# A change to a kernel

A Trainium2 kernel in Tile. Each change is traced through the code before it is run; then its result is given, and at the end why.

## The inputs

The reference program's inputs, by name, type and shape:

~~~text
x: float32 [128, 32, 128]
itok_B_0_8: int32 [128]
itok_B_0_2: int32 [128]
L0_cond_W1: float32 [10, 128, 32]
L0_cond_b1: float32 [10, 32]
L0_cond_W2: float32 [10, 32, 128]
L0_cond_b2: float32 [10, 128]
L0_cond_gamma: float32 [10, 128]
L0_cond_beta: float32 [10, 128]
L0_ffn_w_gate: float32 [512, 128]
L0_ffn_w_up: float32 [512, 128]
L0_ffn_w_down: float32 [128, 512]
L1_cond_wi: float32 [5, 128, 512]
L1_cond_wo: float32 [5, 512, 128]
L1_cond_swi: float32 [2, 128, 512]
L1_cond_swo: float32 [2, 512, 128]
L1_cond_g1: float32 [384, 128]
L1_cond_g2: float32 [128, 3]
L1_ffn_ln1_g: float32 [128]
L1_ffn_ln1_b: float32 [128]
L1_ffn_w_qkv: float32 [128, 384]
L1_ffn_b_qkv: float32 [384]
L1_ffn_w_o: float32 [128, 128]
L1_ffn_b_o: float32 [128]
L1_ffn_ln2_g: float32 [128]
L1_ffn_ln2_b: float32 [128]
L1_ffn_gate_w: float32 [128, 8]
L1_ffn_gate_b: float32 [8]
L1_ffn_W1: float32 [8, 128, 512]
L1_ffn_b1: float32 [8, 512]
L1_ffn_W2: float32 [8, 512, 128]
L1_ffn_b2: float32 [8, 128]
~~~

## The kernel

This version passes the check below.

~~~python
from contextlib import ExitStack, nullcontext
import concourse.bass as bass
import concourse.tile as tile
from concourse import mybir
from concourse._compat import with_exitstack
F32 = mybir.dt.float32
BF16 = mybir.dt.bfloat16
I32 = mybir.dt.int32
U32 = mybir.dt.uint32
F32R = mybir.dt.float32r
AF = mybir.ActivationFunctionType
ALU = mybir.AluOpType
AX = mybir.AxisListType
P = 128
D = 128
F = 512
NB = 128
NTOK = 4096
NT = 35
GS = 4
NE = 8
CAPR = 4096 + 640
NBLK = 71
EVERY = 16
LABELS = None
ET = mybir.EngineType
MAN = [ET.Pool]
XR = 130
BIGI = 1000000
MAGIC = 12582912.0
EPS = 1e-5
C_ID = 0
C_TRI = 128
C_M32 = 256
C_BLK = 384
C_MB = 512
C_MH = 516
C_PM = 520
C_PD = 521
C_PI = 522
C_M16 = 524
C_I8 = 528
C_I35 = 536
C_T4 = 571
C_LANG = 608
C_I140 = 704
C_BO = 844
C_NM = 972
C_EB = 1100
C_I71 = 1108
C_N = 1180
def _const():
    import numpy as np
    c = np.zeros((P, C_N), np.float32)
    p = np.arange(P)
    c[:, C_ID : C_ID + P] = np.eye(P)
    c[:, C_TRI : C_TRI + P] = p[:, None] < p[None, :]
    c[:, C_M32 : C_M32 + P] = p[None, :] // 32
    c[:16, C_BLK : C_BLK + P] = (np.arange(16) % 4)[:, None] == (p // 32)[None, :]
    c[:, C_MB : C_MB + 4] = (p // 32)[:, None] == np.arange(4)[None, :]
    c[:, C_MH : C_MH + 4] = ((p // 8) % 4)[:, None] == np.arange(4)[None, :]
    c[:, C_PM] = p % 32
    c[:, C_PD] = p // 32
    c[:, C_PI] = p
    c[:16, C_M16 : C_M16 + 4] = (np.arange(16) // 4)[:, None] == np.arange(4)[None, :]
    c[:, C_I8 : C_I8 + 8] = np.arange(8)
    c[:, C_I35 : C_I35 + 35] = np.arange(35)
    c[:, C_T4 : C_T4 + 35] = 4 * np.arange(35)
    c[:, C_LANG : C_LANG + 96] = -1.0
    for s in (0, 32, 64):
        c[:, C_LANG + s : C_LANG + s + 10] = np.arange(10)
    c[:, C_I140 : C_I140 + 140] = np.arange(140)
    for s in (10, 42, 74):
        c[s, C_BO : C_BO + P] = 1.0
    c[:4, C_NM : C_NM + P] = np.where((p // 32)[None, :] == np.arange(4)[:, None], 0.0, -1e30)
    c[:, C_EB : C_EB + 8] = np.arange(8) * CAPR
    c[:, C_I71 : C_I71 + 71] = np.arange(71)
    return c
@with_exitstack
def kernel_body(
    ctx: ExitStack,
    tc: tile.TileContext,
    x: bass.AP,
    lang: bass.AP,
    typ: bass.AP,
    l0tab: bass.AP,
    biasr: bass.AP,
    wffn: bass.AP,
    wiwo: bass.AP,
    sw: bass.AP,
    g1p: bass.AP,
    wqkv: bass.AP,
    wo4: bass.AP,
    moew: bass.AP,
    misc: bass.AP,
    cst: bass.AP,
    out: bass.AP,
    dbg=None,
):
    nc = tc.nc
    pe, dve, act, pool, sp = nc.tensor, nc.vector, nc.scalar, nc.gpsimd, nc.sync
    ISQ = 1.0 / (8.0 ** 0.5)
    cp = ctx.enter_context(tc.tile_pool(name="cp", bufs=1))
    sm = ctx.enter_context(tc.tile_pool(name="sm", bufs=2))
    ph1 = ctx.enter_context(ExitStack())
    p1 = ph1.enter_context(tc.tile_pool(name="p1", bufs=1))
    p2 = ph1.enter_context(tc.tile_pool(name="p2", bufs=2))
    ps = ph1.enter_context(tc.tile_pool(name="ps", bufs=1, space=bass.MemoryType.PSUM))
    dp = ctx.enter_context(tc.tile_pool(name="dp", bufs=1, space=bass.MemoryType.DRAM))
    xs = dp.tile([NE * CAPR + P, XR], F32, name="xs")
    x2o = dp.tile([NTOK, D], F32, name="x2o")
    ybuf = dp.tile([2 * NTOK, D], F32, name="ybuf")
    uid = [0]
    PB = {"b": 3, "c": 2, "d": 2, "o": 1}
    def PS(tag="b", dt=F32):
        uid[0] += 1
        return ps.tile([P, 512 if dt == F32 else 1024], dt, tag=tag, name=f"ps{uid[0]}", bufs=PB[tag])
    def sb(pl, shape, dt=F32, tag=None, **kw):
        uid[0] += 1
        return pl.tile(shape, dt, tag=tag, name=f"{tag}_{uid[0]}", **kw)
    def mm(o, l, r, s=True, e=True):
        return pe.matmul(o, l, r, start=s, stop=e)
    def after(ins, prev):
        for q in prev:
            tc.add_manual_dep(
                ins.ins,
                q.ins.name,
                mybir.DependencyInfo(mybir.DependencyClass.Sync, mybir.DependencyReason.DATA),
                reason="scattered rows",
            )
    def disjoint(ins, prev):
        for q in prev:
            tc.declare_no_dep(ins.ins, q.ins, reason="disjoint rows")
    def behind(lst, k):
        return tc.issue_after(lst[-k].ins) if len(lst) >= k else nullcontext()
    wld = []
    c = cp.tile([P, C_N], F32, name="cst_sb")
    lab = cp.tile([P, 2], I32, name="lab")
    sp.dma_start(lab[:, 0:1], lang)
    sp.dma_start(lab[:, 1:2], typ)
    sp.dma_start(c, cst)
    wf = p1.tile([P, 3 * F], F32, name="wf", tag="pr")
    sp.dma_start(wf, wffn)
    bt = p1.tile([96, 384], F32, name="bt", tag="bt")
    pool.memset(bt, 0.0)
    for s in (0, 32, 64):
        sp.dma_start(bt[s : s + 11, :], biasr)
    mi = cp.tile([P, 26], F32, name="mi")
    sp.dma_start(mi, misc)
    wsi = p1.tile([P, 2 * F], F32, name="wsi", tag="hs")
    sp.dma_start(wsi, sw[:, 0 : 2 * F])
    wso = cp.tile([P, 2 * F], F32, name="wso")
    sp.dma_start(wso, sw[:, 2 * F : 4 * F])
    swh = cp.tile([P, 2 * F], F32R, name="swh")
    swl = cp.tile([P, 2 * F], F32R, name="swl")
    wg1 = cp.tile([P, 3 * D], F32, name="wg1")
    sp.dma_start(wg1, g1p)
    wq = cp.tile([P, 3 * D], F32, name="wq")
    sp.dma_start(wq, wqkv)
    wo = cp.tile([P, 4 * D], F32, name="wo")
    sp.dma_start(wo, wo4)
    BQ, BK, BV, G1, B1, G2, B2 = range(7)
    GW, GB, W2G = 7, 15, 23
    ident = c[:, C_ID : C_ID + P]
    identb = cp.tile([P, P], BF16, name="identb")
    dve.tensor_copy(identb, ident)
    trib = cp.tile([P, P], BF16, name="trib")
    dve.tensor_copy(trib, c[:, C_TRI : C_TRI + P])
    ones = cp.tile([P, P], F32, name="ones")
    pool.memset(ones, 1.0)
    onesb = cp.tile([P, P], BF16, name="onesb")
    pool.memset(onesb, 1.0)
    bob = cp.tile([96, P], BF16, name="bob")
    dve.tensor_copy(bob, c[0:96, C_BO : C_BO + P])
    nmb = cp.tile([4, P], BF16, name="nmb")
    dve.tensor_copy(nmb, c[0:4, C_NM : C_NM + P])
    blkb = cp.tile([4, P], BF16, name="blkb")
    dve.tensor_copy(blkb, c[0:4, C_BLK : C_BLK + P])
    mhalf = cp.tile([P, GS], F32, name="mhalf")
    pool.memset(mhalf, -0.5)
    ebase = cp.tile([P, GS], F32, name="ebase")
    pool.memset(ebase, 2.718281828459045)
    labf = cp.tile([P, 2], F32, name="labf")
    dve.tensor_copy(labf, lab)
    oht = cp.tile([P, 5], F32, name="oht")
    dve.tensor_scalar(oht, c[:, C_I8 : C_I8 + 5], labf[:, 1:2], None, ALU.is_equal)
    psa = PS()
    mm(psa[:, 0:5], c[:, C_TRI : C_TRI + P], oht)
    mm(psa[:, 8:13], ones, oht)
    pc = cp.tile([P, 5], F32, name="pc")
    dve.tensor_scalar(pc, psa[:, 8:13], 0.25, 0.375, ALU.mult, ALU.add)
    dve.tensor_scalar(pc, pc, MAGIC, None, ALU.add)
    dve.tensor_scalar(pc, pc, MAGIC, 4.0, ALU.subtract, ALU.mult)
    st5 = cp.tile([P, 6], F32, name="st5")
    dve.memset(st5[:, 0:1], 0.0)
    for e in range(5):
        dve.tensor_add(st5[:, e + 1 : e + 2], st5[:, e : e + 1], pc[:, e : e + 1])
    rk = cp.tile([P, 5], F32, name="rk")
    dve.tensor_add(rk, psa[:, 0:5], st5[:, 0:5])
    dve.tensor_mul(rk, rk, oht)
    pos = cp.tile([P, 4], F32, name="pos")
    dve.tensor_reduce(pos[:, 0:1], rk, AX.X, ALU.add)
    dve.tensor_scalar(pos[:, 1:2], pos[:, 0:1], 0.25, -0.375, ALU.mult, ALU.add)
    dve.tensor_scalar(pos[:, 1:2], pos[:, 1:2], MAGIC, None, ALU.add)
    dve.tensor_scalar(pos[:, 1:2], pos[:, 1:2], MAGIC, None, ALU.subtract)
    dve.scalar_tensor_tensor(pos[:, 2:3], pos[:, 1:2], -4.0, pos[:, 0:1], ALU.mult, ALU.add)
    selq = cp.tile([P, P], F32, name="selq")
    dve.tensor_scalar(selq, c[:, C_M32 : C_M32 + P], pos[:, 2:3], None, ALU.is_equal)
    et = cp.tile([P, 3, NT], F32, name="et")
    dve.tensor_scalar(et[:, 2, :], c[:, C_I35 : C_I35 + NT], pos[:, 1:2], None, ALU.is_equal)
    dve.tensor_scalar(et[:, 0, :], et[:, 2, :], c[:, C_PI : C_PI + 1], None, ALU.mult)
    dve.tensor_scalar(et[:, 1, :], et[:, 2, :], labf[:, 0:1], None, ALU.mult)
    psb = PS()
    mm(psb[:, 0 : 3 * NT], selq, et.rearrange("p a t -> p (a t)"))
    xif = cp.tile([P, NT], F32, name="xif")
    dve.tensor_scalar(xif, psb[:, 0:NT], 32.0, c[:, C_PM : C_PM + 1], ALU.mult, ALU.add)
    xidx = cp.tile([P, NT], I32, name="xidx")
    dve.tensor_copy(xidx, xif)
    widx = cp.tile([P, NT], I32, name="widx")
    dve.tensor_scalar(widx, psb[:, NT : 2 * NT], 32.0, c[:, C_PM : C_PM + 1], ALU.mult, ALU.add)
    valid = cp.tile([P, NT], F32, name="valid")
    dve.tensor_copy(valid, psb[:, 2 * NT : 3 * NT])
    inv = cp.tile([P, NT], F32, name="inv")
    dve.tensor_scalar(inv, valid, -float(BIGI), float(BIGI), ALU.mult, ALU.add)
    oidx = cp.tile([P, NT], I32, name="oidx")
    dve.tensor_add(oidx, xif, inv)
    te = cp.tile([P, NT], F32, name="te")
    dve.tensor_scalar(te, c[:, C_T4 : C_T4 + NT], st5[:, 1:2], None, ALU.is_ge)
    for e in range(2, 5):
        dve.scalar_tensor_tensor(te, c[:, C_T4 : C_T4 + NT], st5[:, e : e + 1], te, ALU.is_ge, ALU.add)
    tei = cp.tile([P, NT], I32, name="tei")
    dve.tensor_copy(tei, te)
    ohl = cp.tile([P, 96], F32, name="ohl")
    dve.tensor_scalar(ohl, c[:, C_LANG : C_LANG + 96], labf[:, 0:1], None, ALU.is_equal)
    pm = cp.tile([P, 4 * NT], F32, name="pm")
    dve.tensor_scalar(pm, c[:, C_I140 : C_I140 + 4 * NT], pos[:, 0:1], None, ALU.is_equal)
    psc = PS()
    mm(psc[0:96, 0 : 4 * NT], ohl, pm)
    ohs = cp.tile([96, 4 * NT], BF16, name="ohs")
    dve.tensor_copy(ohs, psc[0:96, 0 : 4 * NT])
    b3 = cp.tile([96, 384], BF16, name="b3")
    dve.tensor_copy(b3[0:32, :], bt[0:32, :])
    bh = p1.tile([96, 384], BF16, name="bh", tag="bh")
    for s in (32, 64):
        q = slice(s, s + 32)
        dve.tensor_copy(bh[q, :], bt[q, :])
        dve.tensor_sub(bt[q, :], bt[q, :], bh[q, :])
    dve.tensor_copy(b3[32:64, :], bt[32:64, :])
    dve.tensor_copy(bh[64:96, :], bt[64:96, :])
    dve.tensor_sub(b3[64:96, :], bt[64:96, :], bh[64:96, :])
    wt = cp.tile([P, 3 * F], BF16, name="wt")
    wm = cp.tile([P, 16], F32, name="wm")
    dve.tensor_reduce(wm[:, 0:3], wf.rearrange("p (a f) -> p a f", a=3), AX.X, ALU.add, apply_absolute_value=True)
    psd = PS()
    mm(psd[:, 0:3], ones, wm[:, 0:3])
    dve.tensor_scalar(wm[:, 3:6], psd[:, 0:3], 1.0 / (D * F), 1e-5, ALU.mult, ALU.max)
    dve.reciprocal(wm[:, 6:9], wm[:, 3:6])
    dve.tensor_scalar(wm[:, 9:12], wm[:, 3:6], 1.0 / 127.0, None, ALU.mult)
    for i in range(3):
        q = slice(i * F, (i + 1) * F)
        dve.tensor_scalar(wf[:, q], wf[:, q], wm[:, 6 + i : 7 + i], MAGIC, ALU.mult, ALU.add)
    dve.tensor_scalar(wf, wf, MAGIC, 1.0, ALU.subtract, ALU.min)
    dve.tensor_scalar(wt, wf, -1.0, None, ALU.max)
    act.copy(swh, wsi)
    dve.tensor_sub(swl, wsi, swh.bitcast(F32))
    bqm = cp.tile([P, 8], F32, name="bqm")
    dve.tensor_scalar(bqm[:, 0:4], c[:, C_MB : C_MB + 4], mi[:, BQ : BQ + 1], None, ALU.mult)
    dve.tensor_scalar(bqm[:, 4:8], c[:, C_MH : C_MH + 4], mi[:, BK : BK + 1], None, ALU.mult)
    def lnstats(src, n, tag):
        stt = sb(sm, [P, GS, 6], tag=tag + "s")
        mv = sb(sm, [P, GS, 2], tag=tag + "m")
        for j in range(n):
            dve.bn_stats(stt[:, j, :], src[:, j, :])
            dve.bn_aggr(mv[:, j, :], stt[:, j, :])
        r = sb(sm, [P, GS], tag=tag + "r")
        pool.tensor_scalar(r[:, 0:n], mv[:, 0:n, 1], EPS, 1.0, ALU.add, ALU.mult)
        pool.tensor_tensor(r[:, 0:n], r[:, 0:n], mhalf[:, 0:n], ALU.pow)
        return mv, r
    run = cp.tile([P, 1, 8], F32, name="run0")
    dve.tensor_copy(run[:, 0, :], c[:, C_EB : C_EB + 8])
    run = run[:, 0, :]
    xs_sc = []
    x2_sc = []
    fills = []
    zf = cp.tile([P, 4, XR], F32, name="zf")
    pool.memset(zf, 0.0)
    pool.memset(zf[:, :, XR - 1].bitcast(I32), BIGI)
    dmy = sp.dma_start(xs[NE * CAPR : NE * CAPR + P, :], zf[:, 0, :])
    NG = (NT + GS - 1) // GS
    st = {"run": run}
    def group(g):
        t0 = g * GS
        n = min(GS, NT - t0)
        N = n * P
        T = [slice(j * P, (j + 1) * P) for j in range(n)]
        xg = sb(p2, [P, GS, D], tag="xg")
        wg = sb(p2, [P, GS, 257], tag="wg")
        for j in range(n):
            t = t0 + j
            pool.indirect_dma_start(
                out=xg[:, j, :], out_offset=None, in_=x[:, :],
                in_offset=bass.IndirectOffsetOnAxis(ap=xidx[:, t : t + 1], axis=0),
            )
            if g and j % 2:
                yield
        for j in range(n):
            t = t0 + j
            pool.indirect_dma_start(
                out=wg[:, j, :], out_offset=None, in_=l0tab[:, :],
                in_offset=bass.IndirectOffsetOnAxis(ap=widx[:, t : t + 1], axis=0),
            )
            if g and j % 2:
                yield
        ohx = sb(p2, [96, F], BF16, tag="ohx")
        pool.tensor_scalar(
            ohx[:, 0:N].rearrange("p (s k) -> p s k", k=32),
            ohs[:, 4 * t0 : 4 * (t0 + n)].unsqueeze(2).to_broadcast([96, 4 * n, 32]),
            1.0, 0.0, ALU.mult, ALU.add,
        )
        yield
        yield
        pX = PS("b")
        for j in range(n):
            pe.transpose(pX[:, T[j]], xg[:, j, :], ident)
        xT = sb(p1, [P, F], tag="xT")
        act.copy(xT[:, 0:N], pX[:, 0:N])
        pW = PS("b")
        for j in range(n):
            pe.transpose(pW[:, T[j]], wg[:, j, 0:D], ident)
        w1T = sb(p1, [P, F], tag="w1T")
        act.copy(w1T[:, 0:N], pW[:, 0:N])
        yield
        pH = PS("b")
        for j in range(n):
            mm(pH[:, T[j]], w1T[:, T[j]], xT[:, T[j]], True, False)
            mm(pH[:, T[j]], nmb, blkb, False, True)
        hT = sb(p1, [P, F], tag="hT")
        for j in range(n):
            act.activation(hT[:, T[j]], pH[:, T[j]], AF.Relu, bias=wg[:, j, 256:257])
        yield
        pY = PS("b")
        for j in range(n):
            mm(pY[:, T[j]], hT[:, T[j]], wg[:, j, D : 2 * D], True, False)
            mm(pY[:, T[j]], ohx[:, T[j]], b3[:, 0:D], False, True)
        y = sb(p1, [P, GS, D], tag="y")
        dve.tensor_add(y[:, 0:n, :], pY[:, 0:N].rearrange("p (j d) -> p j d", d=D), xg[:, 0:n, :])
        mv, rs = lnstats(y, n, "l0")
        yield
        for jj in range(0, n, 2):
            pG = PS("b")
            for j in range(jj, min(jj + 2, n)):
                mm(pG[:, (j - jj) * 256 : (j - jj) * 256 + 256], ohx[:, T[j]], b3[:, D : 3 * D])
            for j in range(jj, min(jj + 2, n)):
                o = (j - jj) * 256
                dve.scalar_tensor_tensor(y[:, j, :], y[:, j, :], mv[:, j, 0:1], pG[:, o : o + D], ALU.subtract, ALU.mult)
                dve.scalar_tensor_tensor(y[:, j, :], y[:, j, :], rs[:, j : j + 1], pG[:, o + D : o + 256], ALU.mult, ALU.add)
        yield
        s1 = sb(sm, [P, 6, GS], tag="s1")
        dve.tensor_reduce(s1[:, 0, 0:n], y[:, 0:n, :], AX.X, ALU.max, apply_absolute_value=True)
        dve.tensor_scalar(s1[:, 0, 0:n], s1[:, 0, 0:n], 1e-5, None, ALU.max)
        dve.reciprocal(s1[:, 1, 0:n], s1[:, 0, 0:n])
        dve.tensor_scalar(s1[:, 1, 0:n], s1[:, 1, 0:n], 127.0, None, ALU.mult)
        dve.tensor_scalar(s1[:, 2, 0:n], s1[:, 0, 0:n], wm[:, 9:10], None, ALU.mult)
        dve.tensor_scalar(s1[:, 3, 0:n], s1[:, 0, 0:n], wm[:, 10:11], None, ALU.mult)
        for j in range(n):
            dve.tensor_scalar(y[:, j, :], y[:, j, :], s1[:, 1, j : j + 1], MAGIC, ALU.mult, ALU.add)
        yq = sb(p1, [P, GS, D], BF16, tag="yq")
        act.activation(yq[:, 0:n, :], y[:, 0:n, :], AF.Copy, bias=-MAGIC)
        yield
        pQ = PS("b", BF16)
        for j in range(n):
            pe.transpose(pQ[:, T[j]], yq[:, j, :], identb)
        qT = sb(p1, [P, F], BF16, tag="qT")
        dve.tensor_copy(qT[:, 0:N], pQ[:, 0:N])
        yield
        pr = sb(p1, [P, GS, F], tag="pr")
        s2 = sb(sm, [P, 4, GS], tag="s2")
        for j in range(n):
            pg = PS("b")
            mm(pg, qT[:, T[j]], wt[:, 0:F])
            pu = PS("b")
            mm(pu, qT[:, T[j]], wt[:, F : 2 * F])
            gt = sb(p2, [P, F], tag="gt")
            act.activation(gt, pg, AF.Silu, scale=s1[:, 2, j : j + 1])
            dve.tensor_mul(pr[:, j, :], pu, gt)
            dve.tensor_reduce(s2[:, 0, j : j + 1], pr[:, j, :], AX.X, ALU.max, apply_absolute_value=True)
            yield
        dve.tensor_mul(s2[:, 0, 0:n], s2[:, 0, 0:n], s1[:, 3, 0:n])
        dve.tensor_scalar(s2[:, 0, 0:n], s2[:, 0, 0:n], 1e-5, None, ALU.max)
        dve.reciprocal(s2[:, 1, 0:n], s2[:, 0, 0:n])
        dve.scalar_tensor_tensor(s2[:, 1, 0:n], s2[:, 1, 0:n], 127.0, s1[:, 3, 0:n], ALU.mult, ALU.mult)
        dve.tensor_scalar(s2[:, 2, 0:n], s2[:, 0, 0:n], wm[:, 11:12], None, ALU.mult)
        nqs = []
        for j in range(n):
            dve.tensor_scalar(pr[:, j, :], pr[:, j, :], s2[:, 1, j : j + 1], MAGIC, ALU.mult, ALU.add)
            nq = sb(p2, [P, F], BF16, tag="nq", bufs=4)
            pool.tensor_scalar(nq, pr[:, j, :], -MAGIC, 1.0, ALU.add, ALU.mult)
            nqs.append(nq)
        yield
        yield
        wld_ = []
        for j in range(n):
            w = sb(p2, [P, 2 * F], tag="wiwo", bufs=4)
            with behind(wld, 6):
                v = sp.value_load(tei[0:1, t0 + j : t0 + j + 1], min_val=0, max_val=4)
            wld.append(sp.dma_start(w, wiwo[bass.ds(v, 1), :, :].rearrange("a p f -> p (a f)")))
            wld_.append(w)
        x1 = sb(p2, [P, GS, D], tag="x1", bufs=3)
        pD = PS("b")
        nTs = []
        for j in range(n + 1):
            if j < n:
                pN = PS("b", BF16)
                for k in range(4):
                    pe.transpose(pN[:, k * P : (k + 1) * P], nqs[j][:, k * P : (k + 1) * P], identb)
                nT = sb(p2, [P, F], BF16, tag="nT")
                act.copy(nT, pN[:, 0:F])
                nTs.append(nT)
            if j:
                for k in range(4):
                    mm(pD[:, T[j - 1]], nTs[j - 1][:, k * P : (k + 1) * P], wt[:, 2 * F + k * P : 2 * F + (k + 1) * P], k == 0, k == 3)
            yield
        for j in range(n):
            dve.scalar_tensor_tensor(x1[:, j, :], pD[:, T[j]], s2[:, 2, j : j + 1], xg[:, j, :], ALU.mult, ALU.add)
        if dbg:
            sp.dma_start(dbg["x1"][t0 * P : t0 * P + N].rearrange("(j p) d -> p j d", p=P), x1[:, 0:n, :])
        for _ in range(4 - n):
            yield
            yield
        yield
        pT = PS("c")
        for j in range(n):
            pe.transpose(pT[:, T[j]], x1[:, j, :], ident)
        x1T = sb(p1, [P, F], tag="x1T")
        act.copy(x1T[:, 0:N], pT[:, 0:N])
        xh = sb(p1, [P, F], F32R, tag="xh")
        dve.tensor_copy(xh[:, 0:N], x1T[:, 0:N])
        xl = sb(p1, [P, F], F32R, tag="xl")
        dve.tensor_sub(xl[:, 0:N], x1T[:, 0:N], xh[:, 0:N].bitcast(F32))
        yield
        hs = sb(p1, [P, 2, 4, F], tag="hs")
        hes = []
        E = sb(p1, [P, GS, 3 * D], tag="E")
        tk = sb(sm, [16, 3 * D], tag="tk")
        def eo1(j):
            ph = PS("c")
            for k in range(4):
                mm(ph[:, k * P : (k + 1) * P], wld_[j][:, k * P : (k + 1) * P], x1T[:, T[j]])
            he = sb(p2, [P, F], tag="he", bufs=3)
            act.activation(he, ph, AF.Relu)
            hes.append(he)
        for s in range(2):
            for k in range(4):
                ph = PS("c")
                q = slice(s * F + k * P, s * F + (k + 1) * P)
                mm(ph[:, 0:N], swl[:, q], xh[:, 0:N], True, False)
                mm(ph[:, 0:N], swh[:, q], xl[:, 0:N], False, False)
                mm(ph[:, 0:N], swh[:, q], xh[:, 0:N], False, True)
                act.activation(hs[:, s, k, 0:N], ph[:, 0:N], AF.Relu)
                if s and k in (0, 2):
                    eo1(k // 2)
                yield
        for j in range(n):
            pE = PS("c")
            for s in range(2):
                for k in range(4):
                    mm(pE[:, (s + 1) * D : (s + 2) * D], hs[:, s, k, T[j]], wso[:, s * F + k * P : s * F + (k + 1) * P], k == 0, k == 3)
            yield
            for k in range(4):
                mm(pE[:, 0:D], hes[j][:, k * P : (k + 1) * P], wld_[j][:, F + k * P : F + (k + 1) * P], k == 0, k == 3)
            act.copy(E[:, j, :], pE[:, 0 : 3 * D])
            sp.dma_start(tk[4 * j : 4 * j + 4, :], E[0:P:32, j, :])
            if j + 2 < n:
                eo1(j + 2)
            yield
        for _ in range(4 - n):
            yield
            yield
        yield
        yield
        m = 4 * n
        pk = PS("c")
        for i in range(3):
            pe.transpose(pk[:, i * 16 : i * 16 + m], tk[0:m, i * D : (i + 1) * D], ident[0:m, 0:m])
        tkT = sb(sm, [P, 48], tag="tkT")
        for i in range(3):
            dve.tensor_copy(tkT[:, i * 16 : i * 16 + m], pk[:, i * 16 : i * 16 + m])
        yield
        pk = PS("c")
        for i in range(3):
            mm(pk[0:m, 0:D], tkT[:, i * 16 : i * 16 + m], wg1[:, i * D : (i + 1) * D], i == 0, i == 2)
        gh = sb(sm, [16, D], tag="gh")
        dve.tensor_scalar(gh[0:m, :], pk[0:m, 0:D], 0.0, None, ALU.max)
        yield
        pk = PS("c")
        pe.transpose(pk[:, 0:m], gh[0:m, :], ident[0:m, 0:m])
        ghT = sb(sm, [P, 16], tag="ghT")
        dve.tensor_copy(ghT[:, 0:m], pk[:, 0:m])
        yield
        pk = PS("c")
        mm(pk[0:m, 0:3], ghT[:, 0:m], mi[:, W2G : W2G + 3])
        gs = sb(sm, [16, 16], tag="gs")
        dve.tensor_reduce(gs[0:m, 0:1], pk[0:m, 0:3], AX.X, ALU.max, negate=True)
        dve.tensor_scalar(gs[0:m, 1:4], pk[0:m, 0:3], gs[0:m, 0:1], None, ALU.add)
        pool.tensor_tensor(gs[0:m, 1:4], ebase[0:m, 0:3], gs[0:m, 1:4], ALU.pow)
        dve.tensor_reduce(gs[0:m, 4:5], gs[0:m, 1:4], AX.X, ALU.add)
        dve.reciprocal(gs[0:m, 5:6], gs[0:m, 4:5])
        dve.tensor_scalar(gs[0:m, 1:4], gs[0:m, 1:4], gs[0:m, 5:6], None, ALU.mult)
        gm = sb(sm, [16, GS, 3], tag="gm")
        dve.tensor_mul(
            gm[0:m],
            gs[0:m, 1:4].unsqueeze(1).to_broadcast([m, GS, 3]),
            c[0:m, C_M16 : C_M16 + GS].unsqueeze(2).to_broadcast([m, GS, 3]),
        )
        yield
        pk = PS("c")
        mm(pk[:, 0:12], c[0:m, C_BLK : C_BLK + P], gm[0:m].rearrange("p a b -> p (a b)"))
        wk = sb(sm, [P, GS, 3], tag="wk")
        dve.tensor_copy(wk.rearrange("p a b -> p (a b)"), pk[:, 0:12])
        z = sb(p2, [P, GS, D], tag="z")
        for j in range(n):
            dve.tensor_scalar(z[:, j, :], E[:, j, 0:D], wk[:, j, 0:1], None, ALU.mult)
            dve.scalar_tensor_tensor(z[:, j, :], E[:, j, D : 2 * D], wk[:, j, 1:2], z[:, j, :], ALU.mult, ALU.add)
            dve.scalar_tensor_tensor(z[:, j, :], E[:, j, 2 * D : 3 * D], wk[:, j, 2:3], z[:, j, :], ALU.mult, ALU.add)
        if dbg:
            sp.dma_start(dbg["z"][t0 * P : t0 * P + N].rearrange("(j p) d -> p j d", p=P), z[:, 0:n, :])
        mv, rs = lnstats(z, n, "l1")
        zn = sb(p1, [P, GS, D], tag="zn")
        for j in range(n):
            dve.tensor_scalar(zn[:, j, :], z[:, j, :], mv[:, j, 0:1], rs[:, j : j + 1], ALU.subtract, ALU.mult)
        yield
        yield
        yield
        pT = PS("d")
        for j in range(n):
            pe.transpose(pT[:, T[j]], zn[:, j, :], ident)
        zT = sb(p1, [P, F], tag="zT")
        act.activation(zT[:, 0:N], pT[:, 0:N], AF.Identity, bias=mi[:, B1 : B1 + 1], scale=mi[:, G1 : G1 + 1])
        yield
        pq = PS("d")
        mm(pq[:, 0:N], wq[:, 0:D], zT[:, 0:N])
        qm = sb(p1, [P, 4, F], tag="qm")
        for i in range(4):
            act.activation(qm[:, i, 0:N], pq[:, 0:N], AF.Identity, bias=bqm[:, i : i + 1], scale=c[:, C_MB + i : C_MB + i + 1])
        yield
        pk = PS("d")
        mm(pk[:, 0:N], wq[:, D : 2 * D], zT[:, 0:N])
        kb = sb(p1, [P, 4, F], tag="kb")
        for i in range(4):
            dve.tensor_scalar(kb[:, i, 0:N], pk[:, 0:N], c[:, C_MH + i : C_MH + i + 1], bqm[:, 4 + i : 5 + i], ALU.mult, ALU.add)
        yield
        pv = PS("d")
        for j in range(n):
            mm(pv[:, T[j]], zT[:, T[j]], wq[:, 2 * D : 3 * D])
        vm = sb(p1, [P, 4, F], tag="vm")
        yield
        for i in range(4):
            act.activation(vm[:, i, 0:N], pv[:, 0:N], AF.Copy, scale=c[:, C_MB + i : C_MB + i + 1])
        ATs = []
        Us = []
        pO = PS("o")
        for r in range(2 * n + 8):
            if r % 2 == 0 and r // 2 < n:
                j = r // 2
                pS = PS("d")
                for b in range(4):
                    tok = slice(j * P + 32 * b, j * P + 32 * b + 32)
                    for i in range(4):
                        mm(pS[32 * b : 32 * b + 32, i * P : (i + 1) * P], qm[:, i, tok], kb[:, :, tok])
                mx = sb(sm, [P, 3, 16], tag="mx")
                S3 = pS.rearrange("p (h k) -> p h k", k=32)
                dve.tensor_reduce(mx[:, 0, :], S3, AX.X, ALU.max)
                A = sb(p2, [P, F], tag="A")
                A3 = A.rearrange("p (h k) -> p h k", k=32)
                dve.tensor_tensor(A3, S3, mx[:, 0, :].unsqueeze(2).to_broadcast([P, 16, 32]), ALU.subtract)
                act.activation(A, A, AF.Exp, scale=ISQ)
                dve.tensor_reduce(mx[:, 1, :], A3, AX.X, ALU.add)
                dve.reciprocal(mx[:, 2, :], mx[:, 1, :])
                pool.tensor_tensor(A3, A3, mx[:, 2, :].unsqueeze(2).to_broadcast([P, 16, 32]), ALU.mult)
                AT = sb(p2, [P, F], tag="AT", bufs=3)
                dve.transpose(AT, A)
                ATs.append(AT)
            if r % 2 and 0 <= (r - 5) // 2 < n:
                j = (r - 5) // 2
                pU = PS("d")
                for i in range(4):
                    for b in range(4):
                        mm(pU[32 * i : 32 * i + 32, b * P : (b + 1) * P], vm[:, b, j * P + 32 * i : j * P + 32 * i + 32], ATs[j][:, i * P : (i + 1) * P])
                U = sb(p2, [P, 4, 4, 32], tag="U", bufs=3)
                act.activation(U.rearrange("p h b q -> p b h q"), pU.rearrange("p (b h q) -> p b h q", b=4, h=4), AF.Identity, bias=mi[:, BV : BV + 1])
                Us.append(U)
            if r % 2 and 0 <= (r - 7) // 2 < n:
                j = (r - 7) // 2
                for i in range(4):
                    mm(pO[:, T[j]], Us[j][:, i, :, :].rearrange("p b q -> p (b q)"), wo[:, i * D : (i + 1) * D], i == 0, False)
                mm(pO[:, T[j]], bob, b3[:, 0:D], False, True)
            yield
        for _ in range(4 - n):
            yield
            yield
        x2 = sb(p2, [P, GS, D], tag="x2")
        dve.tensor_add(x2[:, 0:n, :], pO[:, 0:N].rearrange("p (j d) -> p j d", d=D), z[:, 0:n, :])
        if dbg:
            sp.dma_start(dbg["x2"][t0 * P : t0 * P + N].rearrange("(j p) d -> p j d", p=P), x2[:, 0:n, :])
        mv, rs = lnstats(x2, n, "l2")
        row = sb(p2, [P, 2, GS, XR], tag="row")
        for j in range(n):
            dve.tensor_scalar(row[:, 0, j, 0:D], x2[:, j, :], mv[:, j, 0:1], rs[:, j : j + 1], ALU.subtract, ALU.mult)
        pool.tensor_scalar(row[:, 1, 0:n, 0:D], row[:, 0, 0:n, 0:D], 1.0, 0.0, ALU.mult, ALU.add)
        xb = sb(p1, [P, GS, D], tag="xb")
        pool.tensor_tensor(xb[:, 0:n, :], x1[:, 0:n, :], x2[:, 0:n, :], ALU.add)
        for j in range(n):
            t = t0 + j
            s = pool.indirect_dma_start(
                out=x2o[:, :], out_offset=bass.IndirectOffsetOnAxis(ap=oidx[:, t : t + 1], axis=0),
                in_=xb[:, j, :], in_offset=None, bounds_check=NTOK - 1, oob_is_err=False,
            )
            disjoint(s, x2_sc)
            x2_sc.append(s)
            if j % 2:
                yield
        yield
        pT = PS("d")
        for j in range(n):
            pe.transpose(pT[:, T[j]], row[:, 0, j, 0:D], ident)
        h2T = sb(p1, [P, F], tag="h2T")
        act.activation(h2T[:, 0:N], pT[:, 0:N], AF.Identity, bias=mi[:, B2 : B2 + 1], scale=mi[:, G2 : G2 + 1])
        yield
        pL = PS("d")
        for j in range(n):
            mm(pL[:, j * 8 : j * 8 + 8], h2T[:, T[j]], mi[:, GW : GW + 8])
        L = sb(sm, [P, GS, 8], tag="L")
        dve.tensor_add(L[:, 0:n, :], pL[:, 0 : 8 * n].rearrange("p (j e) -> p j e", e=8), mi[:, GB : GB + 8].unsqueeze(1).to_broadcast([P, n, 8]))
        mx8 = sb(sm, [P, GS, 8], tag="mx8")
        ix8 = sb(sm, [P, GS, 8], U32, tag="ix8")
        for j in range(n):
            dve.max(mx8[:, j, :], L[:, j, :])
            dve.max_index(ix8[:, j, :], mx8[:, j, :], L[:, j, :])
        ixf = sb(sm, [P, GS, 2], tag="ixf")
        dve.tensor_copy(ixf[:, 0:n, :], ix8[:, 0:n, 0:2])
        O = sb(sm, [P, 2, GS, 8], tag="O")
        for k in range(2):
            dve.tensor_tensor(
                O[:, k, 0:n, :],
                c[:, C_I8 : C_I8 + 8].unsqueeze(1).to_broadcast([P, n, 8]),
                ixf[:, 0:n, k].unsqueeze(2).to_broadcast([P, n, 8]),
                ALU.is_equal,
            )
        Ov = sb(sm, [P, GS, 8], tag="Ov")
        dve.tensor_add(Ov[:, 0:n, :], O[:, 0, 0:n, :], O[:, 1, 0:n, :])
        Ob = sb(sm, [P, GS, 8], BF16, tag="Ob")
        dve.tensor_mul(Ob[:, 0:n, :], Ov[:, 0:n, :], valid[:, t0 : t0 + n].unsqueeze(2).to_broadcast([P, n, 8]))
        e2 = sb(sm, [P, 4, GS], tag="e2")
        dve.tensor_sub(e2[:, 0, 0:n], mx8[:, 0:n, 1], mx8[:, 0:n, 0])
        pool.tensor_tensor(e2[:, 1, 0:n], ebase[:, 0:n], e2[:, 0, 0:n], ALU.pow)
        dve.tensor_scalar(e2[:, 2, 0:n], e2[:, 1, 0:n], 1.0, None, ALU.add)
        dve.reciprocal(e2[:, 3, 0:n], e2[:, 2, 0:n])
        dve.tensor_copy(row[:, 0, 0:n, D], e2[:, 3, 0:n])
        dve.tensor_mul(row[:, 1, 0:n, D], e2[:, 1, 0:n], e2[:, 3, 0:n])
        yield
        pR = PS("d")
        Obf = Ob[:, 0:n, :].rearrange("p j e -> p (j e)")
        mm(pR[:, 0 : 8 * n], trib, Obf)
        mm(pR[:, 32 : 32 + 8 * n], onesb, Obf)
        runs = sb(sm, [P, GS + 1, 8], tag="runs")
        dve.tensor_copy(runs[:, 0, :], st["run"])
        for j in range(n):
            dve.tensor_add(runs[:, j + 1, :], runs[:, j, :], pR[:, 32 + 8 * j : 40 + 8 * j])
        st["run"] = runs[:, n, :]
        RB = sb(sm, [P, GS, 8], tag="RB")
        dve.tensor_add(RB[:, 0:n, :], pR[:, 0 : 8 * n].rearrange("p (j e) -> p j e", e=8), runs[:, 0:n, :])
        ds_ = sb(sm, [P, 2, GS], tag="ds")
        dsi = sb(sm, [P, 2, GS], I32, tag="dsi")
        for k in range(2):
            dve.tensor_mul(O[:, k, 0:n, :], O[:, k, 0:n, :], RB[:, 0:n, :])
            dve.tensor_reduce(ds_[:, k, 0:n], O[:, k, 0:n, :], AX.X, ALU.add)
            dve.tensor_add(dsi[:, k, 0:n], ds_[:, k, 0:n], inv[:, t0 : t0 + n])
            dve.tensor_scalar(row[:, k, 0:n, D + 1].bitcast(I32), xif[:, t0 : t0 + n], float(k * NTOK), None, ALU.add)
        for j in range(n):
            for k in range(2):
                s = pool.indirect_dma_start(
                    out=xs[:, :], out_offset=bass.IndirectOffsetOnAxis(ap=dsi[:, k, j : j + 1], axis=0),
                    in_=row[:, k, j, :], in_offset=None, bounds_check=NE * CAPR - 1, oob_is_err=False,
                )
                disjoint(s, xs_sc + [dmy])
                after(s, fills)
                xs_sc.append(s)
            yield
        if g == NG - 2:
            ri = sm.tile([P, 8], I32, name="ri", tag="ri")
            dve.tensor_copy(ri, st["run"])
            for e in range(NE):
                v = sp.value_load(ri[0:1, e : e + 1], min_val=0, max_val=e * CAPR + NTOK)
                f = sp.dma_start(xs[bass.ds(v, 4 * P), :].rearrange("(p k) d -> p (k d)", p=P), zf.rearrange("p k d -> p (k d)"))
                disjoint(f, xs_sc + fills + [dmy])
                fills.append(f)
        yield
    def weave(gens, every):
        live = []
        k = 0
        while gens or live:
            if gens and k % every == 0:
                live.append(gens.pop(0))
            for q in list(live):
                if LABELS is not None:
                    LABELS.append((nc.next_id(), q.__name__, q.gi_frame.f_locals.get("g", q.gi_frame.f_locals.get("i")), q.gi_frame.f_lineno, k))
                try:
                    next(q)
                except StopIteration:
                    live.remove(q)
            k += 1
    with tc.manual_schedule(engines=set(MAN)):
        weave([group(g) for g in range(NG)], EVERY)
    run = st["run"]
    ph1.close()
    mc = ctx.enter_context(tc.tile_pool(name="mc", bufs=1, reuse_waits="tile"))
    m2 = ctx.enter_context(tc.tile_pool(name="m2", bufs=2, reuse_waits="tile"))
    m3 = ctx.enter_context(tc.tile_pool(name="m3", bufs=4, reuse_waits="tile"))
    mp = ctx.enter_context(tc.tile_pool(name="mp", bufs=8, space=bass.MemoryType.PSUM, reuse_waits="tile"))
    wmoe = mc.tile([P, NE, 1156], F32, name="wmoe")
    for e in range(NE):
        sp.dma_start(wmoe[:, e, :], moew[e])
    bk = mc.tile([P, 3, 8], F32, name="bk")
    dve.tensor_sub(bk[:, 0, :], run, c[:, C_EB : C_EB + 8])
    dve.tensor_scalar(bk[:, 0, :], bk[:, 0, :], 1.0 / P, 127.5 / 256.0, ALU.mult, ALU.add)
    dve.tensor_scalar(bk[:, 0, :], bk[:, 0, :], MAGIC, None, ALU.add)
    dve.tensor_scalar(bk[:, 0, :], bk[:, 0, :], MAGIC, None, ALU.subtract)
    dve.tensor_copy(bk[:, 1, 0:1], bk[:, 0, 0:1])
    for e in range(1, 8):
        dve.tensor_add(bk[:, 1, e : e + 1], bk[:, 1, e - 1 : e], bk[:, 0, e : e + 1])
    dve.tensor_scalar(bk[:, 2, :], bk[:, 0, :], -float(P), float(CAPR), ALU.mult, ALU.add)
    be = mc.tile([P, 3, NBLK], F32, name="be")
    i71 = c[:, C_I71 : C_I71 + NBLK]
    dve.tensor_scalar(be[:, 0, :], i71, bk[:, 1, 0:1], None, ALU.is_ge)
    dve.tensor_scalar(be[:, 1, :], be[:, 0, :], bk[:, 2, 0:1], None, ALU.mult)
    for e in range(1, 8):
        dve.tensor_scalar(be[:, 2, :], i71, bk[:, 1, e : e + 1], None, ALU.is_ge)
        dve.tensor_add(be[:, 0, :], be[:, 0, :], be[:, 2, :])
        dve.scalar_tensor_tensor(be[:, 1, :], be[:, 2, :], bk[:, 2, e : e + 1], be[:, 1, :], ALU.mult, ALU.add)
    dve.scalar_tensor_tensor(be[:, 1, :], i71, float(P), be[:, 1, :], ALU.mult, ALU.add)
    bei = mc.tile([P, 2, NBLK], I32, name="bei")
    dve.tensor_scalar(bei[:, 0, :], be[:, 0, :], 7.0, None, ALU.min)
    dve.tensor_scalar(bei[:, 1, :], be[:, 1, :], float(NE * CAPR), None, ALU.min)
    y_sc = []
    xld = []
    wcp = []
    def block(i):
        xb = sb(m3, [P, XR], tag="mxb", bufs=12)
        with behind(xld, 6):
            v = sp.value_load(bei[0:1, 1, i : i + 1], min_val=0, max_val=NE * CAPR)
        ld = sp.dma_start(xb, xs[bass.ds(v, P), :])
        xld.append(ld)
        if i == 0:
            after(ld, xs_sc + fills + [dmy])
        w = sb(m3, [P, 1156], tag="mw")
        with behind(wcp, 4):
            ve = dve.value_load(bei[0:1, 0, i : i + 1], min_val=0, max_val=7)
        wcp.append(dve.tensor_copy(w, wmoe[:, bass.ds(ve, 1), :].rearrange("p a f -> p (a f)")))
        yield
        yield
        pT = mp.tile([P, 512], F32, tag="mp", name=f"pT{i}")
        pe.transpose(pT[:, 0:P], xb[:, 0:D], ident)
        hT = sb(m3, [P, P], tag="mhT")
        act.activation(hT, pT[:, 0:P], AF.Identity, bias=mi[:, B2 : B2 + 1], scale=mi[:, G2 : G2 + 1])
        yield
        ph = mp.tile([P, 512], F32, tag="mp", name=f"ph{i}")
        for k in range(4):
            mm(ph[:, k * P : (k + 1) * P], w[:, k * P : (k + 1) * P], hT)
        h = sb(m3, [P, F], tag="mh")
        for k in range(4):
            act.activation(h[:, k * P : (k + 1) * P], ph[:, k * P : (k + 1) * P], AF.Relu, bias=w[:, 1152 + k : 1153 + k])
        yield
        yield
        py = mp.tile([P, 512], F32, tag="mp", name=f"py{i}")
        for k in range(4):
            mm(py[:, 0:D], h[:, k * P : (k + 1) * P], w[:, F + k * P : F + (k + 1) * P], k == 0, k == 3)
        yt = sb(m3, [P, D], tag="myt", bufs=8)
        dve.tensor_add(yt, py[:, 0:D], w[:, 1024:1152])
        act.activation(yt, yt, AF.Copy, scale=xb[:, D : D + 1])
        s = pool.indirect_dma_start(
            out=ybuf[:, :], out_offset=bass.IndirectOffsetOnAxis(ap=xb[:, D + 1 : D + 2].bitcast(I32), axis=0),
            in_=yt, in_offset=None, bounds_check=2 * NTOK - 1, oob_is_err=False,
        )
        disjoint(s, y_sc)
        y_sc.append(s)
        yield
    weave([block(i) for i in range(NBLK)], 1)
    for q in range(8):
        a = sb(m2, [P, F], tag="ta", bufs=8)
        b = sb(m2, [P, F], tag="tb")
        d = sb(m2, [P, F], tag="td")
        ld = sp.dma_start(a, x2o[q * 512 : (q + 1) * 512, :].rearrange("(p k) d -> p (k d)", p=P))
        if q == 0:
            after(ld, x2_sc)
        ld = sp.dma_start(b, ybuf[q * 512 : (q + 1) * 512, :].rearrange("(p k) d -> p (k d)", p=P))
        if q == 0:
            after(ld, y_sc)
        sp.dma_start(d, ybuf[NTOK + q * 512 : NTOK + (q + 1) * 512, :].rearrange("(p k) d -> p (k d)", p=P))
        dve.tensor_add(a, a, b)
        dve.tensor_add(a, a, d)
        sp.dma_start(out.rearrange("b s d -> (b s) d")[q * 512 : (q + 1) * 512, :].rearrange("(p k) d -> p (k d)", p=P), a)
def _pack(inputs):
    import numpy as np
    a = {k: np.asarray(v) for k, v in inputs.items()}
    r = {}
    r["x"] = a["x"].reshape(NTOK, D)
    r["lang"] = a["itok_B_0_8"].reshape(NB, 1)
    r["typ"] = a["itok_B_0_2"].reshape(NB, 1)
    w1 = a["L0_cond_W1"].transpose(0, 2, 1).reshape(320, D)
    w2 = a["L0_cond_W2"].reshape(320, D)
    r["l0tab"] = np.concatenate([w1, w2, a["L0_cond_b1"].reshape(320, 1)], 1)
    z = np.zeros((1, 256), np.float32)
    r["biasr"] = np.concatenate(
        [
            np.concatenate([a["L0_cond_b2"], a["L0_cond_gamma"], a["L0_cond_beta"]], 1),
            np.concatenate([a["L1_ffn_b_o"].reshape(1, D), z], 1),
        ],
        0,
    )
    def chunk(w):
        return w.reshape(4, P, D).transpose(1, 0, 2).reshape(P, 4 * D)
    r["wffn"] = np.concatenate([a["L0_ffn_w_gate"].T, a["L0_ffn_w_up"].T, chunk(a["L0_ffn_w_down"].T)], 1)
    r["wiwo"] = np.stack([np.concatenate([a["L1_cond_wi"][e], chunk(a["L1_cond_wo"][e])], 1) for e in range(5)])
    r["sw"] = np.concatenate([a["L1_cond_swi"][0], a["L1_cond_swi"][1], chunk(a["L1_cond_swo"][0]), chunk(a["L1_cond_swo"][1])], 1)
    r["g1p"] = a["L1_cond_g1"].reshape(3, P, D).transpose(1, 0, 2).reshape(P, 3 * D)
    r["wqkv"] = a["L1_ffn_w_qkv"]
    wo4 = np.zeros((P, 4, D), np.float32)
    for i in range(4):
        sel = (np.arange(P) // 8) % 4 == i
        wo4[sel, i, :] = a["L1_ffn_w_o"][sel]
    r["wo4"] = wo4.reshape(P, 4 * D)
    r["moew"] = np.stack(
        [
            np.concatenate(
                [
                    a["L1_ffn_W1"][e],
                    chunk(a["L1_ffn_W2"][e]),
                    np.broadcast_to(a["L1_ffn_b2"][e][None, :], (P, D)),
                    a["L1_ffn_b1"][e].reshape(4, P).T,
                ],
                1,
            )
            for e in range(NE)
        ]
    )
    col = [a["L1_ffn_b_qkv"].reshape(3, P).T]
    col += [a["L1_ffn_" + k].reshape(P, 1) for k in ("ln1_g", "ln1_b", "ln2_g", "ln2_b")]
    col += [a["L1_ffn_gate_w"], np.broadcast_to(a["L1_ffn_gate_b"][None, :], (P, NE)), a["L1_cond_g2"]]
    r["misc"] = np.concatenate(col, 1)
    r["cst"] = _const()
    return {k: np.ascontiguousarray(v) for k, v in r.items()}
_OUTS = [((128, 32, 128), "float32")]
def kernel(**inputs):
    import numpy as _np
    import concourse.bacc as _bacc
    import concourse.tile as _tile
    from concourse import mybir as _mybir
    from concourse.bass_utils import run_bass_kernel_spmd as _run
    nc = _bacc.Bacc("TRN2", target_bir_lowering=False, num_devices=1)
    arrays, args = {}, []
    for name, a in _pack(inputs).items():
        arrays[f"in_{name}_dram"] = a
        args.append(nc.dram_tensor(f"in_{name}_dram", a.shape, _mybir.dt.from_np(a.dtype), kind="ExternalInput").ap())
    for i, (shape, dtype) in enumerate(_OUTS):
        dt = _mybir.dt.from_np(_np.dtype(dtype))
        args.append(nc.dram_tensor(f"out_{i}_dram", shape, dt, kind="ExternalOutput").ap())
    with _tile.TileContext(nc) as tc:
        kernel_body(tc, *args)
    r = _run(nc, [arrays], core_ids=[0])
    got = tuple(r.results[0][f"out_{i}_dram"] for i in range(len(_OUTS)))
    return got[0]
~~~

## The check

Each version is built for the chip and then run in the instruction-level simulator with its race detector on. The run must end, and the outputs must be finite and agree with the reference within bounds. A version can fail by a data race, a semaphore race, a deadlock, NaN or inf, wrong values, a read of memory that it has not written, or a refusal by the build. The simulator fills memory that was never written with NaN and refuses most reads of bytes that still belong to an earlier tile. Tile gives a tile its slot at its first write; tiles of one tag take their slots in the order in which the code first writes them, while other ready work may be reordered; a deadlock over slots is found when the kernel is built.

## Change 1, to the kernel above

~~~diff
--- before.py
+++ after.py
@@ -23,8 +23,6 @@
 NBLK = 71
 EVERY = 16
 LABELS = None
-ET = mybir.EngineType
-MAN = [ET.Pool]
 XR = 130
 BIGI = 1000000
 MAGIC = 12582912.0
@@ -709,8 +707,7 @@
                 except StopIteration:
                     live.remove(q)
             k += 1
-    with tc.manual_schedule(engines=set(MAN)):
-        weave([group(g) for g in range(NG)], EVERY)
+    weave([group(g) for g in range(NG)], EVERY)
     run = st["run"]
     ph1.close()
     mc = ctx.enter_context(tc.tile_pool(name="mc", bufs=1, reuse_waits="tile"))
@@ -864,7 +861,7 @@
     for i, (shape, dtype) in enumerate(_OUTS):
         dt = _mybir.dt.from_np(_np.dtype(dtype))
         args.append(nc.dram_tensor(f"out_{i}_dram", shape, dt, kind="ExternalOutput").ap())
-    with _tile.TileContext(nc) as tc:
+    with _tile.TileContext(nc, schedule_with_timeline_sim=True) as tc:
         kernel_body(tc, *args)
     r = _run(nc, [arrays], core_ids=[0])
     got = tuple(r.results[0][f"out_{i}_dram"] for i in range(len(_OUTS)))
~~~

### Trace

1. Hunks in order.
 - Hunk 1 drops `ET` and `MAN`.
 - Hunk 2 drops `with tc.manual_schedule(engines=set(MAN))`; the `weave` call and its arguments stay. Pool work of the nine groups is touched: tags xg, wg, ohx, nq, l0r/l1r/l2r, gs, A, row, xb, e2, and the scatters into `x2o` and `xs`.
 - Hunk 3 passes `schedule_with_timeline_sim=True` to the TileContext in `kernel()`. No shape, index, bank or tag size alters.

2. Names: are `ET` or `MAN` read elsewhere? `MAN` appeared only in the removed `with`, and `ET` only in `MAN`. `et` in the body is a separate lower-case tile. No NameError follows. How the new keyword is handled inside the context is not printed; the verdict cannot rest on it.

3. The traced program is unchanged: `weave` still opens a group every 16 ticks, with NG = (35+3)//4 = 9 and a last group of n = 3. What is lost is that Pool issues in written order. The question is which values relied on that order rather than on a dependency.

4. Pool compute first. `pool.tensor_scalar(r...)` then `pool.tensor_tensor(r..., ALU.pow)` share tile r, a tracked read after write. A3, `nq`, `gs` and `row[:, 1]` are tile accesses too. The Trainium skill's GPSIMD page says consecutive Pool instructions are no barrier between cores, so Pool order alone was not the protection; tracked waits remain. The chains have no order that only `manual_schedule` gave.

5. Accesses where tracking was switched off: `disjoint(s, x2_sc)`. Each scatter writes `oidx` rows, one token per row; padding gets xif + 1000000 and is skipped by `bounds_check=NTOK - 1`. Reordering group 0 and group 1 scatters writes different rows, so the result is the same.

6. `xs`: `dsi` is the running count plus the exclusive rank. `runs` starts by copying `st["run"]`, a tracked chain on DVE, so rows stay unique whatever order Pool issues. The dummy rows start at NE*CAPR = 37888, above the bound 37887.

7. Fills: group 7 (NG-2) writes 512 rows at each `run` value. Groups 0 to 7 lie below it. Group 8 scatters into those rows and must be later; `after(s, fills)` is a Sync edge and does not need Pool order. Is `fills` full when group 8 traces its scatters? Group 8 starts 16 ticks after group 7 and pads its yields with `4 - n`, so the fills are traced first. Group 8 adds at most 384 rows per expert; 384 + 127 = 511 rows past `run`, inside 512, so block reads meet written rows.

8. Loads of phase two: `after(ld, xs_sc + fills + [dmy])` is only on block 0. Could block 1 load sooner? Both are first writes of tag mxb, which occur in code order, and both issue from SP, so block 1's DMA issues behind block 0's wait. The same holds for tag ta on `x2o` and tb on `ybuf`. The `d` load of q = 0 uses tag td and has no listed edge, but it reads `ybuf`, written through `ybuf[:, :]`; this part was already outside the removed block. Whether history keeps every scatter is not printed.

9. Slots: can free Pool order deadlock? xg has 2 slots: group g reads it last at about tick 23 (x1), and group g+2 writes it at tick 32. nq has 4 slots: group g+1 writes near tick 33, and group g's transposes end near 22. Tag wiwo is tighter: group g+1 loads near tick 34 while group g reads `wld_[3]` near 40, so those SP loads wait while the tk DMAs pass them. SP was free before too, so that pattern already worked.

10. More generally, data edges and per-tag first-write order stay, and the Pool program-order edges are removed. A slot wait that could be met with the extra edges can be met without them. No new cycle appears.

11. Register lives: `behind(wld, 6)` and `behind(wcp, 4)` still bind loads to earlier DMAs or copies. The 8 fill loads have no such edge, yet each is followed by its DMA. No printed limit is exceeded.

12. Space: pools and `bufs` are untouched. PSUM tags b, c, d, o are 3+2+2+1 = 8 banks, as before, and mp's 8 follow `ph1.close()`.

13. Weighing: no certain fault. The riskiest place is group 8's scatter against the fills, closed by `after(s, fills)`; next is the new scheduler mode's effect on slots. The forecast is a pass, with leftover risk in the build.

Verdict before the run: it passes the check (chance of passing: 76 in 100).

### Result

The version passed the check.

## Why change 1 passed

A near version deadlocked:

~~~text
DeadlockException: Deadlock detected!
Tile x1_1083_5948 (needed by I-6062, InstTensorScalarPtr from kernel.py::424) is waiting for a slot of tag 'x1' of pool 'p2' (bufs=3); all of that tag's slots are held by x1_648_3599, x1_798_4420, x1_948_5244.
If the tiles on a line above must be live at the same time, raise bufs= for their tag or give some of them another tag.
  line 867, in kernel: with _tile.TileContext(nc) as tc:
~~~

From that version to this one:

~~~diff
--- before.py
+++ after.py
@@ -24,6 +24,4 @@
 EVERY = 16
 LABELS = None
-ET = mybir.EngineType
-MAN = [ET.Pool, ET.DVE]
 XR = 130
 BIGI = 1000000
@@ -710,6 +708,5 @@
                     live.remove(q)
             k += 1
-    with tc.manual_schedule(engines=set(MAN)):
-        weave([group(g) for g in range(NG)], EVERY)
+    weave([group(g) for g in range(NG)], EVERY)
     run = st["run"]
     ph1.close()
@@ -865,5 +862,5 @@
         dt = _mybir.dt.from_np(_np.dtype(dtype))
         args.append(nc.dram_tensor(f"out_{i}_dram", shape, dt, kind="ExternalOutput").ap())
-    with _tile.TileContext(nc) as tc:
+    with _tile.TileContext(nc, schedule_with_timeline_sim=True) as tc:
         kernel_body(tc, *args)
     r = _run(nc, [arrays], core_ids=[0])
~~~

Nothing here pins an engine's order any more, and that keeps the tight tag `x1` (bufs=3) safe. By the yields, a full group after group 0 writes `x1` at its tick 23 and frees it through `xb`, the Pool add of `x1` and `x2`, at tick 70; group g+3 writes at 48 + 23 = 71, one tick later. The last group has n = 3 and yields less before `x1`: group 8 starts at tick 128 and writes at 128 + 19 = 147, while group 5's `x2` and `xb` come at 80 + 70 = 150. In written order the fourth write precedes the release it needs.

In the near version `MAN = [ET.Pool, ET.DVE]` fixed DVE to that order, so group 8's `scalar_tensor_tensor` into `x1` stood in front of group 5's `dve.tensor_add(x2...)`, and neither could go. The message fits: `x1_1083_5948` waits while three `x1` tiles hold all slots; the running number in the names, counted through the calls of `sb` and `PS`, is 648 for the `x1` of group 5 and 1083 for that of group 8, with 150 calls per full group between, so the holders are groups 5 to 7.

Here `weave` runs without `manual_schedule`, so DVE work of group 5 may go ahead of the waiting write. Besides the dependencies and the `behind` edges, only order within a tag is kept, by Tile's stated rule. The kernel before the change was protected because `MAN = [ET.Pool]` left DVE free.

The trace in hindsight. Step 10 decided it: removing program-order edges while data edges and per-tag order stay adds no cycle. Step 9 checked xg, nq and wiwo but left out `x1`, the tag that deadlocked in the near version, and never ran the short last group, which reaches `x1` at tick 147 against the release at 150. Step 7's order does recount: fills at 112 + 79 = 191, group 8's `xs` scatters from 128 + 72 = 200.

Steps 2 and 13 left the new scheduler keyword open, and step 8 the `d` load's ordering against the `ybuf` scatters; both rested on lines not printed. The pass settles that the build accepts the keyword and that no race was reported in this run, nothing about the chip.

To carry over. When a change adds or removes a pinned engine order, compare by tick each multi-slot tag's next write with the release it needs, and count the short last group separately; a write traced before that release deadlocks if the release needs work that the code puts on the same pinned engine after that write.
